# A change to a kernel

A Trainium2 kernel in raw Bass. Each change is traced through the code before it is run; then its result is given, and at the end why.

## The inputs

From the reference program:

~~~python
kernel_name = 'mk_perceiver_d2_seqx_r4_b8f390'
~~~

The reference program's inputs, by name, type and shape:

~~~text
x: float32 [16, 64, 256]
ctx_1024: float32 [16, 1601, 256]
mask_BxS_ik1: int32 [16, 64]
L0_xattn_Wq: float32 [256, 256]
L0_xattn_bq: float32 [256]
L0_xattn_Wk: float32 [256, 256]
L0_xattn_bk: float32 [256]
L0_xattn_Wv: float32 [256, 256]
L0_xattn_bv: float32 [256]
L0_xattn_Wfc: float32 [256, 256]
L0_xattn_bfc: float32 [256]
L0_attn_W_DQ: float32 [128, 16]
L0_attn_W_UQ: float32 [16, 128]
L0_attn_W_DKV: float32 [256, 16]
L0_attn_W_UKV: float32 [32, 256]
L0_attn_W_QR: float32 [64, 16]
L0_attn_W_KR: float32 [64, 16]
L0_attn_W_O: float32 [16, 16]
L0_attn_q_norm_w: float32 [16]
L0_attn_k_norm_w: float32 [16]
L0_ffn_tile_sigs: float32 [8, 32]
L0_ffn_W: float32 [8, 256, 256]
L0_ffn_b: float32 [8, 256]
L1_xattn_Wq: float32 [256, 256]
L1_xattn_bq: float32 [256]
L1_xattn_Wk: float32 [256, 256]
L1_xattn_bk: float32 [256]
L1_xattn_Wv: float32 [256, 256]
L1_xattn_bv: float32 [256]
L1_attn_W_in: float32 [2056, 256]
L1_attn_conv_w: float32 [512, 1, 4]
L1_attn_conv_b: float32 [512]
L1_attn_A_log: float32 [8, 64]
L1_attn_D: float32 [8]
L1_attn_dt_bias: float32 [8]
L1_attn_W_out: float32 [256, 512]
L1_ffn_gate_w: float32 [64, 256]
L1_ffn_gate_bias: float32 [64]
L1_ffn_We_gate: float32 [64, 256, 128]
L1_ffn_We_up: float32 [64, 256, 128]
L1_ffn_We_down: float32 [64, 128, 256]
L1_ffn_Ws_gate: float32 [256, 128]
L1_ffn_Ws_up: float32 [256, 128]
L1_ffn_Ws_down: float32 [128, 256]
~~~

## The kernel

This version passes the check below. Parts that the changes do not touch are left out, as marked.

~~~python
import math
from contextlib import ExitStack
import numpy as np
import concourse.bass as bass
from concourse import mybir
F32 = mybir.dt.float32
I32 = mybir.dt.int32
BF16 = mybir.dt.bfloat16
ALU = mybir.AluOpType
ACT = mybir.ActivationFunctionType
AX = mybir.AxisListType.X
ds = bass.ds
P = 128
B, S, D = 16, 64, 256
T = B * S
NT = T // P
DH = D // P
NK = 1601
KC = NK // P
# ... lines 20 to 27 left out
E, FE = 64, 128
# ... lines 29 to 32 left out
def bc(ap, axis, n):
    shape = list(ap.shape)
    shape.insert(axis, n)
    return ap.unsqueeze(axis).broadcast_to(shape)
def wait(eng, sem, value):
    if isinstance(value, int) and value <= 0:
        return
    eng.wait_ge(sem, value)
def perceiver(nc, a, out):
    with ExitStack() as ctx:
        def sb(name, shape, dt=F32, own=ctx, side="left"):
            return own.enter_context(nc.sbuf_tensor(name, shape, dt, side=side))
        def sem(name, own=ctx):
            return own.enter_context(nc.semaphore(name))
        ps = ctx.enter_context(nc.psum_tensor("ps", [P, 8, 512], F32))
        xt = sb("xt", [P, NT, D])
        xn = sb("xn", [P, NT, D])
        xnT = sb("xnT", [P, DH, T])
        ident = sb("ident", [P, P])
# ... lines 52 to 66 left out
        s_cp = sem("ln_xnT_copied")
        ln_done = [0]
        def ln_vector(dve, r, between=None):
# ... lines 70 to 78 left out
            if between:
                between(dve)
            dve.wait_ge(s_rstd, r + 1)
            for j in range(NT):
                nc.vector.tensor_scalar(xn[:, j, :], xt[:, j, :], mv[:, j, 0:1], rstd[:, j:j + 1],
                                        ALU.subtract, ALU.mult).then_inc(s_xn, 1)
# ... lines 85 to 92 stand in the diff
                    mm = pe.transpose(ps[:, j % 4, h * P:(h + 1) * P], xn[:, j, h * P:(h + 1) * P], ident[:])
                mm.then_inc(s_tr, 1)
        def ln_scalar(act, r):
            for j in range(NT):
                act.wait_ge(s_tr, r * NT + j + 1)
                nc.scalar.copy(xnT[:, :, j * P:(j + 1) * P],
                               ps[:, j % 4, 0:D].rearrange("p (h t) -> p h t", h=DH)).then_inc(s_cp, 1)
        def layer_norm(sync=None, tensor=None, tensor_end=None, vector=None, vector_end=None):
            r = ln_done[0]
            ln_done[0] += 1
            with nc.Block(no_gpsimd_drain=True) as block:
# ... lines 104 to 116 left out
                def _(pe):
                    if tensor:
                        tensor(pe)
                    ln_tensor(pe, r)
# ... lines 121 to 125 left out
        class Weights:
            def __init__(self, own, s, side="left"):
                self.own, self.s, self.loads, self.side = own, s, [], side
            def put(self, name, shape, src, dt=F32):
                t = sb("w_" + name, shape, dt, own=self.own, side=self.side)
                self.loads.append((t[:], src, self.s))
                return t
            def plain(self, name, src, dt=F32):
                return self.put(name, list(a[src].shape), a[src], dt)
            def rows(self, name, src):
                n = a[src].shape[0] // P
                return self.put(name, [P, n, a[src].shape[1]], a[src].rearrange("(h p) e -> p h e", h=n))
            def on_all(self, name, src):
                return self.put(name, [P, a[src].shape[0]], a[src].partition_broadcast(P))
        def issue(eng, loads):
            for dst, src, s in loads:
                eng.dma_start(dst, src).then_inc(s, 16)
        def weights_x0(st):
            W = Weights(st, sem("x0_query_weights_loaded"))
            W2 = Weights(st, sem("x0_weights_loaded"))
            w = dict(wq=W.rows("x0_wqT", "L0_xattn_WqT"), bq=W.plain("x0_bq", "L0_xattn_bq"),
                     wk=W.rows("x0_wk", "L0_xattn_Wk"), bk=W.plain("x0_bk", "L0_xattn_bk"),
                     maski=W.put("maski", [P, T], a["mask_BxS_ik1"].rearrange("b s -> (b s)").partition_broadcast(P), I32),
                     maskci=W.plain("maskci", "mask_col", I32),
                     wv=W2.rows("x0_wvT", "L0_xattn_WvT"), wfc=W2.rows("x0_wfcT", "L0_xattn_WfcT"),
                     bv=W2.plain("x0_bv", "L0_xattn_bv"), bout=W2.on_all("x0_bfc", "L0_xattn_bfc"))
            w["maskf"] = w["maski"][:].bitcast(F32)
            w["maskcf"] = w["maskci"][:].bitcast(F32)
            w["negc"] = sb("negc", [P, NT], own=st)
            w["loaded"], w["loads"] = W.s, 16 * len(W.loads)
            w["loaded2"], w["loads2"] = W2.s, 16 * len(W2.loads)
            return w, W.loads, W2.loads
        def weights_x1(st):
            W = Weights(st, sem("x1_weights_loaded"), "right")
            w = dict(wq=W.rows("x1_wq", "L1_xattn_Wq"), wk=W.rows("x1_wkT", "L1_xattn_WkT"), wv=W.rows("x1_wv", "L1_xattn_Wv"),
                     bq=W.plain("x1_bq", "L1_xattn_bq"), bk=W.plain("x1_bk", "L1_xattn_bk"), bv=None,
                     bout=W.on_all("x1_bv", "L1_xattn_bv"))
            w["loaded"], w["loads"] = w["loaded2"], w["loads2"] = W.s, 16 * len(W.loads)
            return w, W.loads
        def load_columns(eng, q, u, ctxT, s):
            eng.dma_start(ctxT[:, u, :, :, :].rearrange("p b h k -> p (b h) k"),
                          a["ctx_T"][ds(q * 4, 4), :, :].rearrange("x p k -> p x k")).then_inc(s[u], 16)
        def load_rows(eng, q, u, ctxN, s):
            eng.dma_start(ctxN[:, u, :, 0:KC, :].rearrange("p b c d -> p b (c d)"),
                          a["ctx_1024"][ds(q * 2, 2), 0:KC * P, :].rearrange("b (p c) d -> p b (c d)", c=KC)
                          ).then_inc(s[u], 16)
            eng.dma_start(ctxN[0:KR, u, :, KC, :],
                          a["ctx_1024"][ds(q * 2, 2), KC * P:NK, :].rearrange("b p d -> p b d")).then_inc(s[u], 16)
# ... lines 174 to 181 stand in the diff
        s_rc = sem("x_constants_ready")
        s_qc = sem("x_qcur_ready")
        s_sc = sem("x_scores_done")
        s_mx = sem("x_max_taken")
        s_ex = sem("x_exp_done")
        s_pt = sem("x_probs_transposed")
        s_pca = sem("x_probsT_copied_act")
        s_pcv = sem("x_probsT_copied_dve")
        s_pv = sem("x_pv_done")
# ... lines 191 to 201 stand in the diff
        def first_context(sp, bufs):
            ctxN, ctxT = bufs
            load_columns(sp, 0, 0, ctxT, s_ctxT)
            load_rows(sp, 0, 0, ctxN, s_ctx)
            load_columns(sp, 1, 1, ctxT, s_ctxT)
            load_rows(sp, 1, 1, ctxN, s_ctx)
        def cross_attention(l, weights, masked, bufs, sync_first, sync_second):
# ... lines 209 to 212 left out
            p0 = r * NT
            x_done[0] += 1
            ctxN, ctxT = bufs
            w = weights
            lr = ln_done[0]
            ln_done[0] += 1
# ... lines 219 to 278 stand in the diff
            ssum = own("ssum", [P, 2])
            rsum = own("rsum", [P, 2])
            groups = [(0, 4), (4, 8), (8, 12), (12, 13)]
            with nc.Block(no_gpsimd_drain=True) as block:
                def pe_scores(pe, p, u, q):
                    wait(pe, s_qc, (p + p0) + 1)
                    pe.wait_ge(s_ctxT[u], q * 16 + rt + 16)
                    wait(pe, s_ex, (p + p0))
                    for n in range(4):
                        k0, k1 = n * 512, min(NK, n * 512 + 512)
                        for h in range(DH):
                            for b in range(2):
                                mm = pe.matmul(ps[64 * b:64 * b + 64, n, 0:k1 - k0], qcur[:, u, h, 64 * b:64 * b + 64],
                                               ctxT[:, u, b, h, k0:k1], start=h == 0, stop=h == DH - 1)
                    mm.then_inc(s_sc, 1)
                def pe_transposes(pe, p, u):
                    pe.wait_ge(s_ex, (p + p0) + 1)
                    for g, (c0, c1) in enumerate(groups):
                        if g < 2:
                            wait(pe, s_pca if g == 0 else s_pcv, 2 * (p + p0))
                        else:
                            pe.wait_ge(s_pca if g == 2 else s_pcv, 2 * (p + p0) + 1)
                        for c in range(c0, c1):
                            k = P if c < KC else KR
                            src = prob[:, u, c:KC * P:KC] if c < KC else prob[:, u, KC * P:NK]
                            mm = pe.transpose(ps[0:k, 4 + g % 2, (c - c0) * P:(c - c0 + 1) * P], src, ident[:])
                        mm.then_inc(s_pt, 1)
                def pe_pv(pe, p, u, q):
                    pe.wait_ge(s_pca, 2 * (p + p0) + 2)
                    pe.wait_ge(s_pcv, 2 * (p + p0) + 2)
                    pe.wait_ge(s_ctx[u], q * 32 + rr + 32)
                    wait(pe, s_un, (p + p0))
                    if not (isinstance(p, int) and p < 2):
                        pe.wait_ge(s_res, p + p0 - 1)
                    for c in range(NC_):
                        k = P if c < KC else KR
                        for b in range(2):
                            mm = pe.matmul(ps[64 * b:64 * b + 64, 6, 0:D], pT[0:k, u, c, 64 * b:64 * b + 64],
                                           ctxN[0:k, u, b, c, :], start=c == 0, stop=c == NC_ - 1)
                    mm.then_inc(s_pv, 1)
# ... lines 319 to 373 stand in the diff
                    step(1, 1, 0, 0)
                    step(2, 0, 1, 0)
                    with pe.Fori(1, NT // 2 - 1) as i:
# ... lines 377 to 387 stand in the diff
                    dve.wait_ge(s_sc, (p + p0) + 1)
                    nc.vector.tensor_reduce(mx[:, u:u + 1], ps[:, 0:4, :].rearrange("p a n -> p (a n)")[:, 0:NK], AX, ALU.max)
                    dve.drain()
                    nc.vector.scalar_tensor_tensor(en[:, u:u + 1], mx[:, u:u + 1], 1.0 / 16, rowc[:, ds(p, 1)], ALU.mult, ALU.add)
                    dve.drain()
                    nc.vector.tensor_tensor(nb[:, u:u + 1], rowc[:, ds(p, 1)], en[:, u:u + 1], ALU.subtract).then_inc(s_mx, 1)
                def copy_group(eng, op, p, u, g, s):
                    c0, c1 = groups[g]
                    eng.wait_ge(s_pt, 4 * (p + p0) + g + 1)
                    if not (isinstance(p, int) and p < 2):
                        wait(eng, s_pv, (p + p0) - 1)
# ... lines 399 to 401 left out
                def vec_norm(dve, p, u):
                    dve.wait_ge(s_pv, (p + p0) + 1)
                    if not (isinstance(p, int) and p < 2):
                        wait(dve, s_ut, (p + p0) - 1)
# ... lines 406 to 408 left out
                def vec_residual(dve, p):
                    dve.wait_ge(s_omm, p + p0 + 1)
                    nc.vector.tensor_tensor(xt[:, ds(p, 1), :], xt[:, ds(p, 1), :], ps[:, 6:7, D:2 * D], ALU.add).then_inc(s_res, 1)
                @block.vector
                def _(dve):
# ... lines 414 to 416 left out
                    ln_vector(dve, lr)
                    dve.wait_ge(s_w, w["loads"])
                    if masked:
                        nc.vector.tensor_copy(w["maskf"], w["maski"][:])
                        nc.vector.tensor_copy(w["maskcf"], w["maskci"][:])
# ... lines 422 to 434 stand in the diff
                        copy_group(dve, nc.vector.tensor_copy, p, u, 1, s_pcv)
                        copy_group(dve, nc.vector.tensor_copy, p, u, 3, s_pcv)
                        if not (isinstance(p, int) and p < 2):
                            vec_residual(dve, p - 2)
                    step(1, 1)
# ... lines 440 to 448 left out
                def act_exp(act, p, u):
                    act.wait_ge(s_mx, (p + p0) + 1)
                    if not (isinstance(p, int) and p < 2):
                        wait(act, s_pt, 4 * (p + p0) - 4)
                        wait(act, s_un, (p + p0) - 1)
                    nc.scalar.activation(prob[:, u, :], ps[:, 0:4, :].rearrange("p a n -> p (a n)")[:, 0:NK], ACT.Exp,
                                         bias=nb[:, u:u + 1], scale=1.0 / 16, accum_out=ssum[:, u:u + 1]).then_inc(s_ex, 1)
# ... lines 456 to 483 stand in the diff
                    step(1, 1)
                    step(2, 0)
                    with act.Fori(1, NT // 2 - 1) as i:
# ... lines 487 to 506 stand in the diff
                    pool.wait_ge(s_q2, 4 * r + 4)
                    with pool.Fori(1, NT // 2) as i:
                        load_q(i * 2, 0)
                        load_q(i * 2 + 1, 1)
                @block.sync
                def _(sp):
                    def step(p, u, last=False):
                        if not last:
                            sp.wait_ge(s_sc, (p + p0) + 1)
                            load_columns(sp, p + 2, u, ctxT, s_ctxT)
                        if not (isinstance(p, int) and p < 1):
                            sp.wait_ge(s_pv, (p + p0))
# ... lines 519 to 528 left out
        def weights_latent(st):
            W = Weights(st, sem("latent_weights_loaded"))
# ... lines 531 to 539 left out
            w["loaded"], w["loads"] = W.s, 16 * len(W.loads)
            return w, W.loads
        def latent_and_ffn(w, x1, used, signals):
            def sem(name):
                used.append(signals.enter_context(nc.semaphore(name)))
                return used[-1]
# ... lines 546 to 556 left out
            s_lw, n_lw = w["loaded"], w["loads"]
# ... lines 558 to 567 left out
            def norm_and_composites():
                with ExitStack() as st:
# ... lines 570 to 586 left out
                    def tensor(pe):
# ... lines 588 to 598 left out
                        pe.transpose(ps[:, 6, P:2 * P], hpad[:].rearrange("p a x -> p (a x)"), ident[:])
# ... lines 600 to 602 left out
                        for t in range(NTILE):
                            mm = pe.matmul(ps[:, 5, t * S:(t + 1) * S], sgn[:, t:t + 1].broadcast_to([32, P]), pe_t[:],
                                           start=True, stop=True)
                        mm.then_inc(s_rs, 1)
                    def vector_first(dve):
# ... lines 608 to 616 left out
                        nc.vector.tensor_copy(identb[:], ident[:])
                        nc.vector.tensor_copy(causalb[:], c_causal[:])
                        nc.vector.memset(hpad[:], 0.0)
                        for i, x in enumerate((w["qn"], w["kn"])):
                            nc.vector.tensor_tensor(wpick[:, i, :, :], ident[:].rearrange("p (x d) -> p x d", d=16), bc(x[:], 1, 8), ALU.mult)
# ... lines 622 to 654 left out
            def latent_attention():
                st = ExitStack()
                own = lambda name, shape, dt=F32: sb("la_" + name, shape, dt, own=st)
                HT = T // 2
# ... lines 659 to 676 left out
                s_v = sem("la_v_product")
# ... lines 678 to 680 left out
                with nc.Block(no_gpsimd_drain=True) as block:
                    @block.sync
                    def _(sp):
                        issue(sp, WF.loads)
                    @block.tensor
                    def _(pe):
                        def project(n, x):
                            bank = (first_banks, second_banks)[n][x]
# ... lines 689 to 691 left out
                            pe.matmul(ps[:, bank, :], bd[:, i, :], xnT[:, h, n * HT:(n + 1) * HT], start=True, stop=True).then_inc(s_pj, 1)
                        def sums(n):
                            pe.wait_ge(s_sq, 4 * n + 4)
                            bank = 4 if n == 0 else 7
                            if n == 1:
                                pe.wait_ge(s_ev, 7)
                            for x in range(4):
                                mm = pe.matmul(ps[32 * x:32 * x + 32, bank, :], hsum[:].rearrange("p a x -> p (a x)"), sq[:, x, :], start=True, stop=True)
# ... lines 700 to 709 left out
                        def rotary(n):
# ... lines 711 to 714 left out
                            for h in range(DH):
                                mm = pe.matmul(ps[:, 5 + h, :], bd[:, 2, :], xnT[:, h, n * HT:(n + 1) * HT], start=True, stop=True)
                            mm.then_inc(s_kr, 1)
                        def values(j):
# ... lines 719 to 722 left out
                            for b in range(2):
                                for h in range(DH):
                                    for par in range(2):
                                        mm = pe.matmul(ps[64 * par:64 * par + 64, 4 + 3 * (j % 2), (b * DH + h) * 64:(b * DH + h + 1) * 64],
                                                       xnT[:, h, (2 * j + b) * S:(2 * j + b + 1) * S],
                                                       bdv[:].rearrange("p (x r d) -> p x r d", r=2, d=16)[:, :, par, :], start=True, stop=True)
                            mm.then_inc(s_v, 1)
# ... lines 730 to 745 left out
                    def _(act):
                        def take(n, x):
                            bank = (first_banks, second_banks)[n][x]
# ... lines 749 to 751 left out
                            nc.scalar.activation(sq[:, x, :], ps[:, bank, :], ACT.Square).then_inc(s_sq, 1)
                            if n == 1:
                                act.wait_ge(s_nm0, x + 1)
                            nc.scalar.activation(raw[:, x, :], ps[:, bank, :], ACT.Copy, scale=nwcol[:, x % 2:x % 2 + 1]).then_inc(s_ev, 1)
                        def root(n):
                            act.wait_ge(s_ss, n + 1)
                            nc.scalar.activation(rms[:, n, :], ps[:, 4 if n == 0 else 7, :], ACT.Sqrt, bias=epscol[:, 0:1], scale=1.0 / HD0).then_inc(s_rt, 1)
                        def spread(n, h):
                            act.wait_ge(s_kn, 2 * n + h + 1)
                            for e in range(4):
                                ins = nc.scalar.activation(kz[:, h, e, n * HT:(n + 1) * HT], kn[:, h, :], ACT.Copy, scale=hmask[:, e:e + 1])
                            ins.then_inc(s_kz, 1)
# ... lines 764 to 773 left out
                    def _(dve):
# ... lines 775 to 789 left out
                        def value_blocks(j):
                            dve.wait_ge(s_v, j + 1)
# ... lines 792 to 827 left out
                with nc.Block(no_gpsimd_drain=True) as block:
# ... lines 829 to 836 left out
                    def _(pe):
                        def scores(j):
                            u = j % 2
                            wait(pe, s_sb, j - 1)
                            for h in range(DH):
                                for b in range(2):
                                    tk = slice((2 * j + b) * S, (2 * j + b + 1) * S)
                                    for r in range(2):
                                        rows = slice(64 * r, 64 * r + 64)
                                        dst = ps[64 * b:64 * b + 64, 2 * u + r, h * 4 * S:(h + 1) * 4 * S]
# ... lines 847 to 913 left out
            def routed_ffn():
# ... lines 915 to 921 left out
                s_wp = sem("ffn_weights_placed_pool")
# ... lines 923 to 931 left out
                with nc.Block(no_gpsimd_drain=True) as block:
                    def digits_of(eng, u):
                        return eng.value_load(choice[0:1, u // 2:u // 2 + 1], min_val=0, max_val=8 ** 8 - 1)
                    def place(eng, op, u, digits, which, s):
                        wait(eng, s_mm, u - RING + 1)
                        for g in which:
                            t = (digits >> (3 * (4 * (u % 2) + g))) & 7
                            op(wp[:, u % RING, g, :, :], wf[:, ds(t * DH, DH), :]).then_inc(s, 1)
# ... lines 940 to 958 left out
                    def _(pe):
                        for u in range(16):
                            pe.wait_ge(s_wd, 2 * u + 2)
                            pe.wait_ge(s_wa, sum(len(by_act(x)) for x in range(u + 1)))
                            pe.wait_ge(s_wp, sum(len(by_pool(x)) for x in range(u + 1)))
# ... lines 964 to 1008 left out
            ctx_x1, w_x1, first = x1()
# ... lines 1010 to 1021 left out
        def weights_mixer(st):
            W = Weights(st, sem("mixer_weights_loaded"))
# ... lines 1024 to 1030 left out
        def state_space(w, sync_first):
# ... lines 1032 to 1035 left out
            s_w, n_w = w["loaded"], w["loads"]
# ... lines 1037 to 1090 left out
            with nc.Block(no_gpsimd_drain=True) as block:
# ... lines 1092 to 1116 left out
                def _(pe):
                    pe.wait_ge(s_w, n_w)
# ... lines 1119 to 1152 left out
                    def pairs(k):
# ... lines 1154 to 1160 left out
                        bank = pair_banks[k % 3]
# ... lines 1162 to 1216 left out
                def _(act):
                    act.wait_ge(s_w, n_w)
# ... lines 1219 to 1223 left out
                    def evict(i):
                        act.wait_ge(s_pm, i + 1)
                        src = ps[:, 2 * slot[i]:2 * slot[i] + 2, :].rearrange("p a n -> p (a n)")
                        m = columns[i]
                        c = m % CI
                        if m < CI:
                            nc.scalar.copy(xi[:, c, :, 3:S + 3], src.rearrange("p (b s) -> p b s", s=S)).then_inc(s_ev, 1)
                        elif m < 2 * CI:
                            nc.scalar.activation(sz[:, c, :], src, ACT.Silu).then_inc(s_ev, 1)
                        else:
                            nc.scalar.copy((bT if m < 3 * CI else cT)[:, c, :], src).then_inc(s_ev, 1)
# ... lines 1235 to 1243 left out
                    def begin(k):
                        act.wait_ge(s_g, k + 1)
                        wait(act, s_y, k - 2)
                        bank = pair_banks[k % 3]
                        nc.scalar.copy(gm[:, k % 3, :, :], ps[:, bank:bank + 2, 5 * S:6 * S]).then_inc(s_gi, 1)
# ... lines 1249 to 1288 left out
                def _(dve):
                    nc.vector.memset(xi[:, :, :, 0:3].rearrange("p c b k -> p (c b) k"), 0.0)
                    nc.vector.memset(dt[:, NT * NH:(NT + 3) * NH], 0.0)
                    dve.wait_ge(s_w, n_w)
# ... lines 1293 to 1323 left out
                    def convolve(c):
# ... lines 1325 to 1327 left out
                        for k in range(3):
                            dve.drain()
                            last = nc.vector.scalar_tensor_tensor(acc, xi[:, c, :, k:k + S], cw[:, 4 * c + k:4 * c + k + 1], acc,
                                                                  ALU.mult, ALU.add)
                        last.then_inc(s_cv, 1)
# ... lines 1333 to 1335 left out
                    def gather(k):
                        dve.wait_ge(s_gi, k + 1)
                        bank = pair_banks[k % 3]
                        for l in range(2, LV + 1):
                            if l > 2:
                                dve.drain()
                            ins = nc.vector.copy_predicated(gm[:, k % 3, :, :], bc(chosen[:, l * S:(l + 1) * S], 1, 2),
                                                            ps[:, bank:bank + 2, (l - 2) * S:(l - 1) * S])
                        ins.then_inc(s_gr, 1)
# ... lines 1345 to 1392 left out
        def weights_moe(st):
            W = Weights(st, sem("moe_weights_loaded"), "right")
# ... lines 1395 to 1400 left out
        def experts(w):
# ... lines 1402 to 1405 left out
            s_w, n_w = w["loaded"], w["loads"]
# ... lines 1407 to 1434 left out
            tiles = own("tiles", [P, E])
            through = own("upto", [P, E])
            first = own("first", [P, E])
# ... lines 1438 to 1460 left out
            with nc.Block(no_gpsimd_drain=True) as block:
                @block.sync
                def _(sp):
                    sp.dma_start(xn_rows.rearrange("(j p) d -> p j d", p=P), xn[:]).then_inc(s_rows, 16)
                @block.tensor
                def _(pe):
                    pe.wait_ge(s_w, n_w)
# ... lines 1468 to 1472 left out
                    for j in range(NT + 2):
# ... lines 1474 to 1479 left out
                        if 1 <= j < NT + 1:
                            pe.wait_ge(s_hh2, j)
                            wait(pe, s_hc2, j - 1)
                            pe.transpose(ps[:, 6, 0:P], hh[:, (j - 1) % 2, :], ident[:]).then_inc(s_ht2, 1)
# ... lines 1484 to 1494 left out
                    pe.matmul(ps[0:1, 3, 0:P], owner[:], ident[:], start=True, stop=True).then_inc(s_et, 1)
# ... lines 1496 to 1500 left out
                def _(act):
                    act.wait_ge(s_gp, 1)
                    nc.scalar.activation(sg[:].rearrange("p j e -> p (j e)"), ps[:, 0, :], ACT.Exp, scale=-1.0).then_inc(s_ge, 1)
                    for j in range(NT + 2):
# ... lines 1505 to 1509 left out
                        if 1 <= j < NT + 1:
                            act.wait_ge(s_ht2, j)
                            wait(act, s_dn2, j - 2)
                            nc.scalar.copy(hT[:, (j - 1) % 2, :], ps[:, 6, 0:P]).then_inc(s_hc2, 1)
                        if j >= 2:
                            act.wait_ge(s_dn2, j - 1)
                            wait(act, s_ya2, j - 3)
                            nc.scalar.copy(ysh[:, j % 2, :], ps[:, 7, 0:D]).then_inc(s_yc2, 1)
# ... lines 1518 to 1529 left out
                def _(dve):
                    dve.wait_ge(s_w, n_w)
# ... lines 1532 to 1678 left out
            with nc.Block(no_gpsimd_drain=True) as block:
# ... lines 1680 to 1707 left out
                def _(dve):
# ... lines 1709 to 1715 left out
                    def step(n, m, g, live):
                        if isinstance(n, int) and 4 <= n < PEEL:
                            weight_of(n - 4)
                        if live(0):
# ... lines 1720 to 1722 left out
                            nc.vector.tensor_scalar(idx[:, a4:a4 + 1], idxt[:, ds(k, 1)], 0, None, ALU.add).then_inc(s_ic, 1)
# ... lines 1724 to 1733 left out
                        if live(5):
# ... lines 1735 to 1737 left out
                            nc.vector.tensor_scalar(row[:, a4:a4 + 1], rowt[:, ds(k, 1)], 0, None, ALU.add).then_inc(s_rw, 1)
                    run(dve, step, 5)
                @block.scalar
                def _(act):
                    def step(n, m, g, live):
# ... lines 1743 to 1747 left out
                        if live(1):
# ... lines 1749 to 1752 left out
                            nc.scalar.copy(ysb[:, a4, :], ps[:, 4 + a2, 0:D]).then_inc(s_yc, 1)
# ... lines 1754 to 1775 left out
                def _(sp):
                    def step(n, m, g, live):
                        if live(0):
                            e = sp.value_load(etab[0:1, ds(n, 1)], min_val=0, max_val=E - 1)
                            wait(sp, s_dn, n - 3)
                            sp.dma_start(wgu[:, m, :, :, :].rearrange("p h x f -> p (h x f)"),
                                         a["moe_gate_up"][ds(e, 1), :, :].rearrange("o p f -> p (o f)")).then_inc(s_wl[m], 16)
                            sp.dma_start(wdn[:, m, :], a["L1_ffn_We_down"][ds(e, 1), :, :].rearrange("o p f -> p (o f)")).then_inc(s_wl[m], 16)
# ... lines 1784 to 1791 left out
            with nc.Block(no_gpsimd_drain=True) as block:
# ... lines 1793 to 1811 left out
                def _(act):
                    for j in range(1, NT, 2):
                        for k in range(8):
                            ins = nc.scalar.activation(diag[:, j // 2, k, :], ident[:], ACT.Copy, scale=w8[:, j, k:k + 1])
                        ins.then_inc(s_dg, 1)
# ... lines 1817 to 1821 left out
                def _(dve):
                    for j in range(NT):
                        if j % 2 == 0:
                            dve.wait_ge(s_yg[j % RING], 16 * (j // RING + 1))
                            y = yg[:, j % RING, :].rearrange("p (k d) -> p k d", k=8)
                            for k in range(8):
                                ins = nc.vector.scalar_tensor_tensor(xt[:, j, :], y[:, k, :], w8[:, j, k:k + 1], xt[:, j, :], ALU.mult, ALU.add)
                                dve.drain()
                        else:
                            dve.wait_ge(s_ws, j // 2 + 1)
                            ins = nc.vector.tensor_tensor(xt[:, j, :], xt[:, j, :], ps[:, j // 2, 0:D], ALU.add)
                        ins.then_inc(s_ya, 1)
# ... lines 1834 to 1839 left out
        def x0_first(sp):
            sp.dma_start(xt[:], a["x"].rearrange("(j b) s d -> (b s) j d", b=2)).then_inc(s_x, 16)
            sp.dma_start(ident[:], a["c_ident"]).then_inc(s_const, 16)
# ... lines 1843 to 1851 left out
        def x1_memory():
            bufs1 = context_buffers("x1", x1)
            w_x1, loads_x1 = weights_x1(x1)
            def first(sp):
# ... lines 1856 to 1876 left out
def _constants():
# ... lines 1878 to 1890 left out
    for l in range(LV):
        w = 32 >> l
        mid = tc // (2 * w) * 2 * w + w - 1
        right = tc > mid
# ... lines 1895 to 1911 left out
def _arrays(inputs):
    t = {k: np.ascontiguousarray(v) for k, v in inputs.items()}
    lay = {}
    def column(v):
        return np.ascontiguousarray(v.reshape(-1, P).T)
# ... lines 1917 to 1965 left out
~~~

## The check

Each version is built for the chip and then run in the instruction-level simulator with its race detector on. The run must end, and the outputs must be finite and agree with the reference within bounds. A version can fail by a data race, a semaphore race, a deadlock, NaN or inf, wrong values, a read of memory that it has not written, or a refusal by the build. The simulator fills memory that was never written with NaN and refuses most reads of bytes that still belong to an earlier tile.

## Change 1, to the kernel above

~~~diff
--- before.py
+++ after.py
@@ -85,8 +85,8 @@
         def ln_gpsimd(pool, r):
             pool.wait_ge(s_stat, r + 1)
             nc.gpsimd.tensor_tensor(rstd[:], vare[:], neghalf[:, 0:NT], ALU.pow).then_inc(s_rstd, 1)
-        def ln_tensor(pe, r):
-            for j in range(NT):
+        def ln_tensor(pe, r, first=0, last=NT):
+            for j in range(first, last):
                 pe.wait_ge(s_xn, r * NT + j + 1)
                 wait(pe, s_cp, r * NT + j - 3 if j > 3 else 0)
                 for h in range(DH):
@@ -174,8 +174,10 @@
         s_ctx = [sem(f"ctx_rows_loaded{u}") for u in range(2)]
         s_ctxT = [sem(f"ctx_cols_loaded{u}") for u in range(2)]
         x_done = [0]
-        s_qmm = sem("x_q_product")
-        s_q = sem("x_q_ready")
+        s_wt = sem("x_weight_transposed")
+        s_wf = sem("x_weight_copied")
+        s_wp = sem("x_weight_product")
+        s_wc = sem("x_weight_ready")
         s_q2mm = sem("x_qk_product")
         s_qb = sem("x_q_dot_bk")
         s_q2 = sem("x_qk_ready")
@@ -191,11 +193,11 @@
         s_un = sem("x_u_normalised")
         s_ut = sem("x_u_transposed")
         s_uc = sem("x_uT_copied")
-        s_vmm = sem("x_v_product")
-        s_v = sem("x_v_ready")
         s_omm = sem("x_out_product")
         s_res = sem("x_residual_added")
         s_bias = sem("x_out_bias_added")
+        s_bo = sem("x0_out_bias_ready")
+        CW = 2
         def context_buffers(l, own):
             return (sb(l + "ctxN", [P, 2, 2, NC_, D], own=own, side="right"),
                     sb(l + "ctxT", [P, 2, 2, DH, NK], own=own, side="right"))
@@ -219,60 +221,94 @@
             own = lambda name, shape, dt=F32: sb(l + name, shape, dt, own=st)
             wq, wk, wv, bq, bk, bv = (w[k] for k in ("wq", "wk", "wv", "bq", "bk", "bv"))
             s_w = w["loaded"]
-            QT = xn[:].rearrange("p j d -> p (j d)").rearrange("p (h t) -> p h t", h=DH)
-            Q2T = xnT
+            Q2T = xn[:].rearrange("p j (h t) -> p h j t", h=DH)
             rowc = own("rowc", [P, NT])
+            turned = own("turned", [P, DH, D])
+            small = own("small", [P, 5])
+            wdone = 2 * r
+            def pe_turn_weight(pe, src, bank):
+                for h in range(DH):
+                    for g in range(DH):
+                        mm = pe.transpose(ps[:, bank, g * D + h * P:g * D + (h + 1) * P], src[:, h, g * P:(g + 1) * P], ident[:])
+                mm.then_inc(s_wt, 1)
+            def pe_composite(pe, right, bank):
+                for h in range(DH):
+                    for g in range(DH):
+                        mm = pe.matmul(ps[:, bank, h * D:(h + 1) * D], turned[:, g, h * P:(h + 1) * P], right[:, g, :],
+                                       start=g == 0, stop=g == DH - 1)
+                return mm
+            def pe_query_weights(pe):
+                pe.wait_ge(s_w, w["loads"])
+                pe_turn_weight(pe, wq, 4)
+                pe.wait_ge(s_wf, wdone + 1)
+                pe_composite(pe, wk, 5)
+                def column(x, left, right):
+                    for g in range(DH):
+                        mm = pe.matmul(ps[:, 6, x:x + 1], left(g), right[:, g:g + 1], start=g == 0, stop=g == DH - 1)
+                    return mm
+                for e in range(DH):
+                    column(e, lambda g: wk[:, g, e * P:(e + 1) * P], bq)
+                for h in range(DH):
+                    column(2 + h, lambda g: turned[:, g, h * P:(h + 1) * P], bk)
+                column(4, lambda g: bq[:, g:g + 1].broadcast_to([P, P]), bk).then_inc(s_wp, 1)
+            def act_query_weights(act):
+                act.wait_ge(s_wt, wdone + 1)
+                nc.scalar.copy(turned[:].rearrange("p h d -> p (h d)"), ps[:, 4, :]).then_inc(s_wf, 1)
+                act.wait_ge(s_wp, wdone + 1)
+                nc.scalar.copy(wq[:].rearrange("p h d -> p (h d)"), ps[:, 5, :])
+                nc.scalar.copy(small[:], ps[:, 6, 0:5]).then_inc(s_wc, 1)
+            def pe_value_weights(pe):
+                pe.wait_ge(w["loaded2"], w["loads2"])
+                pe_turn_weight(pe, wv, 6)
+                pe.wait_ge(s_wf, wdone + 2)
+                pe_composite(pe, w["wfc"], 6)
+                for g in range(DH):
+                    mm = pe.matmul(ps[:, 7, 0:D], bv[:, g:g + 1].broadcast_to([P, P]), w["wfc"][:, g, :], start=g == 0, stop=g == DH - 1)
+                mm.then_inc(s_wp, 1)
+            def act_value_weights(act):
+                act.wait_ge(s_wt, wdone + 2)
+                nc.scalar.copy(turned[:].rearrange("p h d -> p (h d)"), ps[:, 6, :]).then_inc(s_wf, 1)
+                act.wait_ge(s_wp, wdone + 2)
+                nc.scalar.copy(wv[:].rearrange("p h d -> p (h d)"), ps[:, 6, :]).then_inc(s_wc, 1)
             def pe_queries(pe, n, banks):
                 for e in range(DH):
                     for h in range(DH):
                         mm = pe.matmul(ps[:, banks[e], :], wq[:, h, e * P:(e + 1) * P], xnT[:, h, n * 512:(n + 1) * 512],
                                        start=h == 0, stop=h == DH - 1)
-                    mm.then_inc(s_qmm, 1)
-            def pe_carried(pe, n, banks):
-                pe.wait_ge(s_q, 4 * r + 2 * n + 2)
-                for e in range(DH):
-                    for h in range(DH):
-                        mm = pe.matmul(ps[:, banks[e], :], wk[:, h, e * P:(e + 1) * P], QT[:, h, n * 512:(n + 1) * 512],
-                                       start=h == 0, stop=h == DH - 1)
                     mm.then_inc(s_q2mm, 1)
             def pe_constants(pe, n, bank):
                 for j in range(4):
                     for h in range(DH):
-                        mm = pe.matmul(ps[:, bank, j:j + 1], QT[:, h, (4 * n + j) * P:(4 * n + j + 1) * P], bk[:, h:h + 1],
+                        mm = pe.matmul(ps[:, bank, j:j + 1], xnT[:, h, (4 * n + j) * P:(4 * n + j + 1) * P], small[:, 2 + h:3 + h],
                                        start=h == 0, stop=h == DH - 1)
                 mm.then_inc(s_qb, 1)
-            def act_queries(act, n, banks):
-                for e in range(DH):
-                    act.wait_ge(s_qmm, 4 * r + 2 * n + e + 1)
-                    nc.scalar.activation(QT[:, e, n * 512:(n + 1) * 512], ps[:, banks[e], :], ACT.Identity,
-                                         bias=bq[:, e:e + 1]).then_inc(s_q, 1)
-            def vec_carried(dve, n, banks):
+            def vec_queries(dve, n, banks):
                 for e in range(DH):
                     dve.wait_ge(s_q2mm, 4 * r + 2 * n + e + 1)
-                    dst = Q2T[:, e, n * 512:(n + 1) * 512]
+                    dst = Q2T[:, e, 4 * n:4 * n + 4, :]
+                    src = ps[:, banks[e], :].rearrange("p (j t) -> p j t", j=4)
                     if masked:
-                        ins = nc.vector.tensor_tensor(dst, ps[:, banks[e], :], w["maskf"][:, n * 512:(n + 1) * 512], ALU.mult)
+                        ins = nc.vector.scalar_tensor_tensor(dst, src, small[:, e:e + 1],
+                                                             w["maskf"][:, n * 512:(n + 1) * 512].rearrange("p (j t) -> p j t", j=4),
+                                                             ALU.add, ALU.mult)
                     else:
-                        ins = nc.vector.tensor_copy(dst, ps[:, banks[e], :])
+                        ins = nc.vector.tensor_scalar(dst, src, small[:, e:e + 1], None, ALU.add)
                     ins.then_inc(s_q2, 1)
             def vec_constants(dve, n, bank):
                 dve.wait_ge(s_qb, 2 * r + n + 1)
                 tiles = slice(4 * n, 4 * n + 4)
+                nc.vector.tensor_scalar(rowc[:, tiles], ps[:, bank, 0:4], small[:, 4:5], 1.0 / 16, ALU.add, ALU.mult).then_inc(s_rc, 1)
+                dve.drain()
                 if masked:
-                    nc.vector.scalar_tensor_tensor(rowc[:, tiles], ps[:, bank, 0:4], 1.0 / 16, w["maskcf"][:, tiles],
-                                                   ALU.mult, ALU.mult).then_inc(s_rc, 1)
+                    nc.vector.tensor_tensor(rowc[:, tiles], rowc[:, tiles], w["maskcf"][:, tiles], ALU.mult)
                     dve.drain()
                     nc.vector.tensor_tensor(rowc[:, tiles], rowc[:, tiles], w["negc"][:, tiles], ALU.add)
-                    dve.drain()
-                else:
-                    nc.vector.tensor_scalar(rowc[:, tiles], ps[:, bank, 0:4], 1.0 / 16, None, ALU.mult).then_inc(s_rc, 1)
                     dve.drain()
             qcur = own("qcur", [P, 2, DH, P])
             prob = own("prob", [P, 2, NK])
             pT = own("pT", [P, 2, NC_, P])
             un = own("un", [P, 2, D])
             UT = own("UT", [P, 2, DH, P])
-            vT = own("vT", [P, 2, DH, P])
             mx = own("mx", [P, 2])
             en = own("en", [P, 2])
             nb = own("nb", [P, 2])
@@ -319,55 +355,42 @@
                 def pe_ut(pe, p, u):
                     pe.wait_ge(s_un, (p + p0) + 1)
                     wait(pe, s_uc, (p + p0))
-                    if masked:
-                        wait(pe, s_v, p)
                     for h in range(DH):
                         mm = pe.transpose(ps[:, 7, h * P:(h + 1) * P], un[:, u, h * P:(h + 1) * P], ident[:])
                     mm.then_inc(s_ut, 1)
-                def pe_v(pe, p, u):
-                    if masked:
-                        if isinstance(p, int) and p == 0:
-                            pe.wait_ge(w["loaded2"], w["loads2"])
-                        pe.wait_ge(s_uc, p + 1)
-                        for e in range(DH):
-                            for h in range(DH):
-                                mm = pe.matmul(ps[:, 7, D + e * P:D + (e + 1) * P], wv[:, h, e * P:(e + 1) * P], UT[:, u, h, :],
-                                               start=h == 0, stop=h == DH - 1)
-                        mm.then_inc(s_vmm, 1)
                 def pe_out(pe, p, u):
-                    if masked:
-                        pe.wait_ge(s_v, p + 1)
-                    else:
-                        pe.wait_ge(s_uc, p + p0 + 1)
-                    src, ww = (vT, w["wfc"]) if masked else (UT, wv)
+                    pe.wait_ge(s_uc, p + p0 + 1)
                     for h in range(DH):
-                        mm = pe.matmul(ps[:, 6, D:2 * D], src[:, u, h, :], ww[:, h, :], start=h == 0, stop=h == DH - 1)
+                        mm = pe.matmul(ps[:, 6, D:2 * D], UT[:, u, h, :], wv[:, h, :], start=h == 0, stop=h == DH - 1)
                     mm.then_inc(s_omm, 1)
                 @block.tensor
                 def _(pe):
                     if r == 0:
                         pe.wait_ge(s_const, 16)
-                    ln_tensor(pe, lr)
-                    pe.wait_ge(s_w, w["loads"])
+                    pe_query_weights(pe)
+                    ln_tensor(pe, lr, 0, 4)
+                    pe.wait_ge(s_wc, CW * r + 1)
+                    pe.wait_ge(s_cp, lr * NT + 4)
+                    pe_queries(pe, 0, (4, 5))
+                    pe_constants(pe, 0, 6)
+                    ln_tensor(pe, lr, 4, NT)
                     pe.wait_ge(s_cp, lr * NT + NT)
-                    pe_queries(pe, 0, (0, 1))
-                    pe_carried(pe, 0, (4, 5))
-                    pe_constants(pe, 0, 2)
+                    pe_scores(pe, 0, 0, 0)
                     pe.wait_ge(s_rc, 2 * r + 1)
-                    pe_scores(pe, 0, 0, 0)
                     pe_queries(pe, 1, (6, 7))
+                    pe.wait_ge(s_q2, 4 * r + 2)
                     pe_transposes(pe, 0, 0)
-                    pe_carried(pe, 1, (6, 7))
                     pe.wait_ge(s_q2, 4 * r + 4)
                     pe_constants(pe, 1, 7)
+                    pe.wait_ge(s_rc, 2 * r + 2)
+                    if masked:
+                        pe_value_weights(pe)
+                        pe.wait_ge(s_wc, CW * r + 2)
+                        pe.wait_ge(s_bo, 1)
                     def step(p, u, q, qb):
                         pe_scores(pe, p, u, q)
-                        if not (isinstance(p, int) and p < 2):
-                            pe_v(pe, p - 2, u)
                         pe_pv(pe, p - 1, 1 - u, qb)
                         pe_transposes(pe, p, u)
-                        if isinstance(p, int) and p == 1:
-                            pe.wait_ge(s_rc, 2 * r + 2)
                         pe_ut(pe, p - 1, 1 - u)
                         if not (isinstance(p, int) and p < 2):
                             pe_out(pe, p - 2, u)
@@ -377,11 +400,9 @@
                         step(i * 2 + 1, 1, i, i)
                         step(i * 2 + 2, 0, i + 1, i)
                     step(NT - 1, 1, NT // 2 - 1, NT // 2 - 1)
-                    pe_v(pe, NT - 2, 0)
                     pe_pv(pe, NT - 1, 1, NT // 2 - 1)
                     pe_ut(pe, NT - 1, 1)
                     pe_out(pe, NT - 2, 0)
-                    pe_v(pe, NT - 1, 1)
                     pe.wait_ge(s_res, p0 + NT - 1)
                     pe_out(pe, NT - 1, 1)
                 def vec_max(dve, p, u):
@@ -422,13 +443,17 @@
                         dve.drain()
                         nc.vector.tensor_scalar(w["negc"][:], w["maskcf"], -NEG, NEG, ALU.mult, ALU.add)
                         dve.drain()
-                    vec_carried(dve, 0, (4, 5))
-                    vec_constants(dve, 0, 2)
+                    dve.wait_ge(s_wc, CW * r + 1)
+                    vec_queries(dve, 0, (4, 5))
+                    vec_constants(dve, 0, 6)
                     vec_max(dve, 0, 0)
+                    vec_queries(dve, 1, (6, 7))
                     copy_group(dve, nc.vector.tensor_copy, 0, 0, 1, s_pcv)
                     copy_group(dve, nc.vector.tensor_copy, 0, 0, 3, s_pcv)
-                    vec_carried(dve, 1, (6, 7))
                     vec_constants(dve, 1, 7)
+                    if masked:
+                        dve.wait_ge(s_wp, wdone + 2)
+                        nc.vector.tensor_tensor(w["bout"][:], w["bout"][:], ps[:, 7, 0:D], ALU.add).then_inc(s_bo, 1)
                     def step(p, u):
                         vec_max(dve, p, u)
                         vec_norm(dve, p - 1, 1 - u)
@@ -456,28 +481,17 @@
                 def act_ut(act, p, u):
                     act.wait_ge(s_ut, p + p0 + 1)
                     nc.scalar.copy(UT[:, u, :, :], ps[:, 7, 0:D].rearrange("p (h t) -> p h t", h=DH)).then_inc(s_uc, 1)
-                def act_v(act, p, u):
-                    if masked:
-                        if isinstance(p, int) and p == 0:
-                            act.wait_ge(w["loaded2"], w["loads2"])
-                        act.wait_ge(s_vmm, p + 1)
-                        for e in range(DH):
-                            ins = nc.scalar.activation(vT[:, u, e, :], ps[:, 7, D + e * P:D + (e + 1) * P], ACT.Identity,
-                                                       bias=bv[:, e:e + 1])
-                        ins.then_inc(s_v, 1)
                 @block.scalar
                 def _(act):
+                    act_query_weights(act)
                     ln_scalar(act, lr)
-                    act.wait_ge(s_w, w["loads"])
-                    act_queries(act, 0, (0, 1))
                     act_exp(act, 0, 0)
-                    act_queries(act, 1, (6, 7))
                     copy_group(act, nc.scalar.copy, 0, 0, 0, s_pca)
                     copy_group(act, nc.scalar.copy, 0, 0, 2, s_pca)
+                    if masked:
+                        act_value_weights(act)
                     def step(p, u):
                         act_exp(act, p, u)
-                        if not (isinstance(p, int) and p < 2):
-                            act_v(act, p - 2, u)
                         copy_group(act, nc.scalar.copy, p, u, 0, s_pca)
                         copy_group(act, nc.scalar.copy, p, u, 2, s_pca)
                         act_ut(act, p - 1, 1 - u)
@@ -487,20 +501,20 @@
                         step(i * 2 + 1, 1)
                         step(i * 2 + 2, 0)
                     step(NT - 1, 1)
-                    act_v(act, NT - 2, 0)
                     act_ut(act, NT - 1, 1)
-                    act_v(act, NT - 1, 1)
                 @block.gpsimd
                 def _(pool):
                     def load_q(p, u):
                         if not (isinstance(p, int) and p < 2):
                             wait(pool, s_sc, (p + p0) - 1)
-                        nc.gpsimd.tensor_copy(qcur[:, u, :, :], Q2T[:, :, ds(p * P, P)]).then_inc(s_qc, 1)
+                        nc.gpsimd.tensor_copy(qcur[:, u, :, :].rearrange("p h t -> p (h t)"), xn[:, ds(p, 1), :].rearrange("p j d -> p (j d)")).then_inc(s_qc, 1)
                     ln_gpsimd(pool, lr)
                     pool.wait_ge(s_q2, 4 * r + 2)
                     load_q(0, 0)
                     load_q(1, 1)
                     pool.wait_ge(w["loaded2"], w["loads2"])
+                    if masked:
+                        pool.wait_ge(s_bo, 1)
                     pool.wait_ge(s_xn, lr * NT + NT)
                     for j in range(NT):
                         nc.gpsimd.tensor_tensor(xt[:, j, :], xt[:, j, :], w["bout"][:], ALU.add).then_inc(s_bias, 1)
~~~

### Trace

1. Hunks in order.
 - `ln_tensor` takes `first`, `last`.
 - Semaphores `s_qmm`, `s_q`, `s_vmm`, `s_v` go; `s_wt`, `s_wf`, `s_wp`, `s_wc`, `s_bo` and `CW = 2` come.
 - `Q2T` becomes a view of `xn` instead of `xnT`; `turned` (2048 B) and `small` (20 B) arrive, `vT` (2048 B) goes.
 - New weight composites use banks 4, 5, 6 (query) and 6, 7 (value). Queries become one product, and constants read `xnT` and `small`.
 - `pe_v` and `act_v` go, and `pe_out` reads `UT` and `wv`.
 - PE, DVE and ACT prologues are reordered. DVE adds bank 7 into `bout`; Pool reads `xn` tiles in `load_q` and waits `s_bo`.

2. Is the query algebra right? `pe_turn_weight` puts the transpose of `src[:, h, g*P:...]` at `g*D + h*P`, so `turned[:, g, h*P:...]` holds output feature g on partitions and input block h on columns. `pe_composite` sums g into `h*D:(h+1)*D`, giving Wq·Wk as [input, carried]. That is the layout `wq[:, h, e*P:...]` needs. `small[:, 0:2]` is Wkᵀbq, `small[:, 2:4]` is Wq·bk, and `small[:, 4]` is bq·bk on every partition through the broadcast stationary operand. Expanding (Wq x + bq) through wk and bk gives exactly these terms. The mask multiplies after the add, as before, and `rowc` becomes ((c+k)/16)·mask + negc. The values agree.

3. Are the accumulation groups safe? In bank 5 the h=0 group ends before h=1 starts. The five columns of bank 6 are also sequential groups. The Trainium skill (PSUM page) says `first_mm` clears bits, not data, so closed groups keep their sums. Bank 4 is filled by transposes only, 4 × 128 = 512 columns.

4. Do the counters match? For r=0, `wdone`=0: `s_wt`, `s_wf`, `s_wp` and `s_wc` each reach 1 for the query part and 2 for the value part. For r=1, `wdone`=2 and the waits ask for 3, as does `CW * r + 1`. The first call delivered 2 because it is masked. `s_q2mm` takes one increment per e: 1, 2, 3, 4 for r=0, matching `4*r + 2*n + e + 1`. Each new semaphore is incremented by a single engine.

5. Is `xn` overwritten too early? `vec_queries(0)` writes tiles 0..3. It waits for `s_q2mm`, set by matmuls issued after `ln_tensor(0, 4)`; the TensorE page says matmuls complete in program order, so the transposes' reads are over. `vec_queries(1)` writes tiles 4..7 after `pe_queries(1)`, behind `ln_tensor(4, NT)`. DVE itself wrote all eight tiles first, and PE's `s_xn` wait orders those writes ahead through the same chain. `Q2T[:, e, 4n:4n+4, :]` has shape [P,4,128], like the split PSUM bank and mask. Tile p then holds (h t) contiguously, exactly what the Pool copy takes. Tiles 0 and 1 follow `s_q2` ≥ 4r+2, and the rest follow 4r+4. SBUF operands are legal on Pool.

6. Does the early query product read unfinished `xnT`? `pe.wait_ge(s_cp, lr*NT+4)` covers tokens 0..511. ACT's later writes are to tokens 512 and up, which are disjoint. `s_wc` covers `wq` and `small`: the increment is on ACT's last copy, after its strict-FIFO predecessor that writes `wq`. PE and DVE both wait for it. `xnT` is no longer overwritten, so `pe_constants(1)` reads genuine values.

7. PSUM banks in the prologue:
 - Bank 4 is read by ACT before `s_wf`, banks 5 and 6 before `s_wc`; `pe_queries(0, (4,5))` and `pe_constants(0, 6)` follow.
 - `pe_scores(0)` takes banks 0..3 after `s_cp` reaches lr·NT+8, so the layer-norm reads are finished.
 - Queries 1 write bank 6 after `s_rc` ≥ 2r+1, which is on the instruction that reads bank 6. Bank 7 is free.
 - Transposes into banks 4 and 5 follow `s_q2` ≥ 4r+2, closing `vec_queries(0)`'s reads.
 - `pe_constants(1, 7)` follows `s_q2` ≥ 4r+4.
 - Value transposes on bank 6 follow that wait, and the bias row on bank 7 follows `s_rc` ≥ 2r+2.
 ACT then reads bank 6 and DVE bank 7; PE waits for both `s_wc` and `s_bo` before `step(1, ...)`. No shared bank remains open.

8. Value algebra and `bout`: turned wvT times wfc gives [input, out], the right operand for `UT`. bv·wfc lands on all rows and is added to `bout`. Both W2 arrays reach DVE through PE's `loaded2` wait and `s_wp` ≥ 2, so the DMA of `bout` precedes the in-place add. ACT overwrites `wv` after `s_wp` ≥ 2, past PE's transposes. `turned` is rewritten after `s_wt` ≥ 2, past the query reads. Pool waits for `s_bo` before reading `bout`, and x1 has no such wait or need.

9. Can the prologue deadlock? PE needs `s_qc` 1, which needs Pool's `load_q(0)` after `s_q2` 2; Pool's `s_bo` wait comes after both initial loads. DVE goes queries 0, constants 0, max 0, queries 1, copies 1 and 3, constants 1, then `s_wp`. PE supplies queries 0, constants 0, scores 0, queries 1, transposes, constants 1, value weights, in the same order. ACT does exp, copies 0 and 2, then value weights. Transpose group 2 needs ACT copy 0 and group 3 needs DVE copy 1, both reachable. No cycle appears.

10. Does moving `loaded2` earlier hang? PE now needs it before scores 1; formerly Pool needed it before `load_q(2)`. The sync lines that issue W2 are left out, so a load held behind the second `s_sc` cannot be excluded; nothing printed puts it there.

11. Steady loop: with `pe_v` gone, is `UT[:, u]` reused early? `act_ut(p)` waits for `pe_ut(p)` in step p+1. `pe_out(p-2)`, its last reader, ran in step p. At p=3, `pe_out(1)` belongs to step 3 and `pe_ut(3)` to step 4. At the end `pe_ut(7)` follows `pe_out(5)`. `pe_out(0)` writes bank 6 after `pe_ut(1)`'s `s_un` wait, so the norm read is finished. `pe_pv(2)` waits for residual 0, and `pe_out(7)` has the explicit `s_res` wait. `UT` readiness is `s_uc` ≥ p+p0+1.

12. Operands and space: vector instructions take one PSUM tensor each, and pointer scalars are fp32 [P,1]. SBUF grows by about 20 bytes plus padding, and one more semaphore is held; neither total can be formed from the print. The local `s_wp` in the routed FFN is its own scope.

13. Forecast: the riskiest access is the DVE overwrite of `xn` tiles while normalised data is still being transposed, closed by `dve.wait_ge(s_q2mm, ...)` behind in-order PE work. The remaining doubt is the unseen issue point of W2. No fault follows from the printed lines, so the version should pass.

Verdict before the run: it passes the check (chance of passing: 87 in 100).

### Result

The version passed the check. It also gave the right result on a Trainium2 chip.

## Why change 1 passed

A near version failed with a data race:

~~~text
RaceCondition: Single-core race (core 0)
WRITE(xn) without proper synchronization with prior op READ(xn) which is PE instruction #39, but this WRITE is only synchronized with PE instructions through #30.
Prior Instruction I-101 :  PE Matmult wait:S[ln_xnT_copied]>=1 out=[dt.float32@ps_set:[[4096, 128], [1, 128]]] in=[dt.float32@ident_set:[[128, 128], [1, 128]], dt.float32@xn_set+1024:[[2048, 128], [1, 128]]] start_tensor_calc=True stop_tensor_calc=True is_transpose=True tile_size=(128, 128) tile_position=(0, 0) 
[cut]
~~~

From that version to this one:

~~~diff
--- before.py
+++ after.py
@@ -222,5 +222,5 @@
             wq, wk, wv, bq, bk, bv = (w[k] for k in ("wq", "wk", "wv", "bq", "bk", "bv"))
             s_w = w["loaded"]
-            Q2T = xn[:].rearrange("p j d -> p (j d)").rearrange("p (h t) -> p h t", h=DH)
+            Q2T = xn[:].rearrange("p j (h t) -> p h j t", h=DH)
             rowc = own("rowc", [P, NT])
             turned = own("turned", [P, DH, D])
@@ -286,10 +286,12 @@
                 for e in range(DH):
                     dve.wait_ge(s_q2mm, 4 * r + 2 * n + e + 1)
-                    dst = Q2T[:, e, n * 512:(n + 1) * 512]
+                    dst = Q2T[:, e, 4 * n:4 * n + 4, :]
+                    src = ps[:, banks[e], :].rearrange("p (j t) -> p j t", j=4)
                     if masked:
-                        ins = nc.vector.scalar_tensor_tensor(dst, ps[:, banks[e], :], small[:, e:e + 1], w["maskf"][:, n * 512:(n + 1) * 512],
+                        ins = nc.vector.scalar_tensor_tensor(dst, src, small[:, e:e + 1],
+                                                             w["maskf"][:, n * 512:(n + 1) * 512].rearrange("p (j t) -> p j t", j=4),
                                                              ALU.add, ALU.mult)
                     else:
-                        ins = nc.vector.tensor_scalar(dst, ps[:, banks[e], :], small[:, e:e + 1], None, ALU.add)
+                        ins = nc.vector.tensor_scalar(dst, src, small[:, e:e + 1], None, ALU.add)
                     ins.then_inc(s_q2, 1)
             def vec_constants(dve, n, bank):
@@ -506,5 +508,5 @@
                         if not (isinstance(p, int) and p < 2):
                             wait(pool, s_sc, (p + p0) - 1)
-                        nc.gpsimd.tensor_copy(qcur[:, u, :, :], Q2T[:, :, ds(p * P, P)]).then_inc(s_qc, 1)
+                        nc.gpsimd.tensor_copy(qcur[:, u, :, :].rearrange("p h t -> p (h t)"), xn[:, ds(p, 1), :].rearrange("p j d -> p (j d)")).then_inc(s_qc, 1)
                     ln_gpsimd(pool, lr)
                     pool.wait_ge(s_q2, 4 * r + 2)
~~~

The change puts the query product into `xn` while later layer-norm tiles are still being transposed out of it. What keeps it right is the layout `Q2T = xn[:].rearrange("p j (h t) -> p h j t", h=DH)` with `dst = Q2T[:, e, 4 * n:4 * n + 4, :]`. For n=0 both values of e touch only `xn` tiles 0..3, whose transposes PE finished before the products that raise `s_q2mm`. Tiles 4..7 are written only for n=1, after `pe_queries(pe, 1, (6, 7))`, which PE issues behind `ln_tensor(pe, lr, 4, NT)`.

The near version used "(h t)" over the whole row of 2048 elements. There e=1, n=0 covers elements 1024..1535, which are tiles 4 and 5. The message shows a PE transpose reading `xn_set+1024`, the start of tile 4, with wait `S[ln_xnT_copied]>=1`. That is the `j - 3` wait at j=4. The write was synchronized only through PE instruction #30, while the read is #39. The message does not print the writer, but counting the PE matmuls and transposes gives it: 18 for the query weights, 8 for `ln_tensor(pe, lr, 0, 4)` and 4 for `pe_queries` end at #30, and 8 for `pe_constants` put the transpose of tile 4 at #39. A write synchronized through #30 is the DVE instruction of `vec_queries` with n=0, e=1. The rule comes from the message: a write must be ordered after an earlier read of the same bytes. Program order on PE, which the TensorE skill page supports for matmuls, carries that order here.

The trace in hindsight. The forecast was right. Step 5 decided it: it matched the tiles written per n with the transposes issued before the corresponding product. One slip is in step 8: it says "Both W2 arrays", but `W2` loads four (`wv`, `wfc`, `bv` and `bout`). The ordering it argues still holds, because PE waits for `w["loads2"]`, which covers all four. Step 10 rested on left-out sync lines; the pass settles that doubt for the simulator, and the chip run gave the right result. Step 12 left the space total open, and the build settled it.

To carry over. When a result is written into a buffer whose later tiles are still being read, work out which tiles each write covers under the view's actual layout, and check that the semaphore waited on follows the reads of exactly those tiles.
